# A change to a kernel

A Trainium2 kernel in raw Bass. Each change is traced through the code before it is run; then its result is given, and at the end why.

## The inputs

From the reference program:

~~~python
kernel_name = 'mk_gnn_preln_d2_gnn_r8_91cdb6'
~~~

The reference program's inputs, by name, type and shape:

~~~text
x: float32 [6250, 128]
src: int32 [206250]
dst: int32 [206250]
edge_attr_50: float32 [206250, 50]
edge_type_3: int32 [206250]
node_type_3: int32 [6250]
L0_gnn_emb_table: float32 [3, 128]
L0_gnn_W: float32 [3, 128, 128]
L0_gnn_att_src: float32 [3, 128]
L0_gnn_att_dst: float32 [3, 128]
L0_gnn_bias: float32 [3, 128]
L1_gnn_fW1: float32 [50, 128]
L1_gnn_fb1: float32 [128]
L1_gnn_fW2: float32 [128, 128]
L1_gnn_fb2: float32 [128]
L1_gnn_dW: float32 [128, 128]
L1_gnn_db: float32 [128]
L1_gnn_uW1: float32 [128, 128]
L1_gnn_ub1: float32 [128]
L1_gnn_uW2: float32 [128, 128]
L1_gnn_ub2: float32 [128]
~~~

## The kernel

This version passes the check below. Parts that the changes do not touch are left out, as marked.

~~~python
import numpy as np
import concourse.bass as bass
from concourse import mybir
from contextlib import ExitStack
N, D, NT, RBF = 6250, 128, 3, 50
E = 206250
P = 128
CH = 6
UE = CH * P
SL = 6
NU = -(-E // (UE * SL)) * SL
TURNS = NU // SL
EP = NU * UE
W = 32
KEYS = NT * W
# ... lines 16 to 18 left out
GN = G * P
NP = TILES * P
NW = NP + W
PASSES = NP // W
ROW = 132
# ... lines 24 to 26 left out
STEP = 2.0 ** 50
# ... lines 28 to 31 left out
def gather(eng, out, table, idx, done):
    eng.indirect_dma_start(out=out, out_offset=None, in_=table[:, :],
                           in_offset=bass.IndirectOffsetOnAxis(ap=idx, axis=0)).then_inc(done, 16)
class Held:
    def __init__(self, nc, ctx):
        sb = lambda name, shape, dt=fp32: ctx.enter_context(nc.sbuf_tensor(name, shape, dt))
# ... lines 38 to 43 left out
        self.iota = c[:, 4 * P:4 * P + KEYS]
        self.kind = c[:, 4 * P + KEYS:]
        self.rows_w = sb("rows_w", [P, NT, 64])
        self.dst = sb("dst", [P, NU, CH], u16)
        self.key = sb("key", [P, NU, CH], bf16)
        self.ubase = sb("ubase", [P, NU])
        self.base = sb("base", [P, NU])
# ... lines 51 to 71 left out
def prepare(nc, h, a, acc, state, typ, table):
    with ExitStack() as ctx:
        sb = lambda name, shape, dt=fp32: ctx.enter_context(nc.sbuf_tensor("pr_" + name, shape, dt))
        pb = lambda name, n=1024: ctx.enter_context(nc.psum_tensor("pr_" + name, [P, n], fp32))
        sem = lambda name: ctx.enter_context(nc.semaphore("pr_" + name))
        raw = sb("raw", [P, NU, CH], i32)
# ... lines 78 to 80 left out
        score = sb("score", [P, 2 * NT])
# ... lines 82 to 86 left out
        (cst_in, dst_in, typ_in, w_in, att_in, emb_in, nt_in) = (sem(k) for k in "cst_in dst_in typ_in w_in att_in emb_in nt_in".split())
        x_in, out_done, rows_free = ([sem(f"{k}{s}") for s in range(2)] for k in ("x_in", "out_done", "rows_free"))
        (s_lims, s_dst, s_turned, s_cols, s_spread, s_steps, s_weights, s_score, s_const, s_filled, s_onehot, s_emb, s_stats, s_var, s_dev,
         s_inv, s_shift, s_relu, s_feat, s_turn, s_xt, s_scores, s_acc, s_as, s_begun, s_blank) = (sem(k) for k in (
# ... lines 91 to 93 left out
        def _(sp):
            def types(g):
                sp.dma_start(nt_i[:, :], a["node_type_3"][0:1, bass.ds(g * GN, GN)].to_broadcast([3, GN])).then_inc(nt_in, 16)
# ... lines 97 to 100 left out
            sp.dma_start(raw[:, :, :], a["dst"][:, :, :]).then_inc(dst_in, 16)
            sp.dma_start(x[:, 1, :, :], a["x"][1, :, :, :]).then_inc(x_in[1], 16)
            sp.dma_start(wt[:, :, :], a["w_t"][:, :, :]).then_inc(w_in, 16)
# ... lines 104 to 108 left out
            sp.wait_ge(s_dst, 2)
            sp.dma_start(raw[:, :, :], a["edge_type_3"][:, :, :]).then_inc(typ_in, 16)
# ... lines 111 to 120 left out
        def _(pool):
            pool.sem_inc(rows_free[0], 1)
            pool.sem_inc(rows_free[1], 1)
# ... lines 124 to 128 left out
            def store(g, s, count, first):
                if not first:
                    pool.wait_ge(out_done[1 - s], 16 * count)
                    pool.sem_inc(rows_free[1 - s], 1)
                pool.wait_ge(s_feat, g + 1)
                pool.wait_ge(s_as, g + 1)
                pool.dma_start(table[bass.ds(g * GN, GN), :].rearrange("(t p) r -> p t r", p=P), rows[:, s, :, :]).then_inc(out_done[s], 16)
# ... lines 136 to 141 left out
        def _(pe):
# ... lines 143 to 161 left out
            pe.wait_ge(w_in, 16)
# ... lines 163 to 173 left out
            last.then_inc(s_turned, 1)
            turn(0, 0)
            embeddings(1)
            pe.wait_ge(s_score, 1)
# ... lines 178 to 197 left out
        def _(act):
            def finish_group(g, s):
                act.wait_ge(s_xt, g + 1)
                nc.scalar.copy(acc[:, :, bass.ds(g * GN, GN)], xt[:, :].unsqueeze(1).to_broadcast([P, NT, GN])).then_inc(s_acc, 1)
                act.wait_ge(s_scores, g + 1)
                nc.scalar.copy(rows[:, s, :, D:D + NT], ps_s[:, 8:8 + NT * G].rearrange("p (t k) -> p t k", k=NT)).then_inc(s_as, 1)
            def group(g, s, first):
                act.wait_ge(s_var, g + 1)
                nc.scalar.activation(dev[:, :], moments[:, :, 1], ACT.Sqrt, bias=eps[:, :]).then_inc(s_dev, 1)
# ... lines 207 to 216 left out
        def _(dve):
            def normalised(g, s, count, first):
# ... lines 219 to 221 left out
                nc.vector.tensor_tensor(rows[:, s, :, 0:D], relu[:, :, :], ps_e[:, 0:GN].rearrange("p (t f) -> p t f", t=G), ALU.add).then_inc(s_feat, 1)
            def turned(g, first):
                dve.wait_ge(s_turn, g + 1)
                if not first:
                    dve.wait_ge(s_acc, g)
                    dve.wait_ge(s_scores, g)
                nc.vector.tensor_copy(xt[:, :], ps_x[:, 0:GN]).then_inc(s_xt, 1)
            def group(g, s, count, before, first=False):
# ... lines 230 to 234 left out
                nc.vector.tensor_scalar(nt1h[:, :], nt_i[:, :], h.kind[0:3, :], None, ALU.is_equal).then_inc(s_onehot, 1)
# ... lines 236 to 240 left out
                dve.sem_inc(s_begun, 1)
# ... lines 242 to 247 left out
                nc.vector.scalar_tensor_tensor(out=shift[:, :], in0=moments[:, :, 0], scalar=-1.0, in1=inv[:, :],
                                               op0=ALU.mult, op1=ALU.mult).then_inc(s_shift, 1)
# ... lines 250 to 258 left out
            nc.vector.tensor_reduce(out=lim[:, 0, :], in_=raw[:, :, :], op=ALU.min, axis=AX.X).then_inc(s_dst, 1)
            nc.vector.tensor_reduce(out=lim[:, 1, :], in_=raw[:, :, :], op=ALU.max, axis=AX.X).then_inc(s_lims, 1)
            nc.vector.tensor_copy(h.dst[:, :, :], raw[:, :, :]).then_inc(s_dst, 1)
            dve.wait_ge(s_weights, 1)
            nc.vector.tensor_copy(score[:, :], ps_s[:, 0:2 * NT]).then_inc(s_score, 1)
            dve.wait_ge(s_score, 1)
            dve.wait_ge(s_blank, 1)
            nc.vector.tensor_copy(h.rows_w[:, :, 0], score[:, NT:2 * NT])
            nc.vector.tensor_tensor(h.rows_w[:, :, 32], score[:, 0:NT], score[:, NT:2 * NT], ALU.add)
            group(1, 1, 0, (0, 0, True))
            dve.wait_ge(s_turned, 1)
# ... lines 270 to 273 left out
            nc.vector.tensor_copy(typ[:, :, :], raw[:, :, :])
# ... lines 275 to 280 left out
            nc.vector.tensor_copy(h.ubase[:, :], ps_l[:, 0:NU]).then_inc(s_steps, 1)
            dve.wait_ge(s_steps, 1)
            nc.vector.tensor_tensor(span[:, :], ps_l[:, 512:512 + NU], h.ubase[:, :], ALU.subtract).then_inc(s_steps, 1)
# ... lines 284 to 287 left out
            nc.vector.tensor_scalar(h.wide[:, :], top[:, :], W - 0.5, None, ALU.is_gt).then_inc(s_steps, 1)
            dve.wait_ge(s_steps, 4)
            nc.vector.tensor_scalar(h.narrow[:, :], h.wide[:, :], -1.0, 1.0, ALU.mult, ALU.add)
            nc.vector.tensor_scalar(h.passes[:, :], h.wide[:, :], PASSES - 1.0, 1.0, ALU.mult, ALU.add)
            turned(g, False)
STEPS = 8
def start_pass(nc, dve, h, r, steps, key_ready, begun, rel, typ=None, less_key=None):
    done = [0]
    def link(ins):
        done[0] += 1
        ins.then_inc(steps, 1)
        dve.wait_ge(steps, r * STEPS + done[0])
    link(nc.vector.tensor_tensor(h.base[:, :], h.ubase[:, :], h.narrow[:, :].to_broadcast([P, NU]), ALU.mult))
    link(nc.vector.tensor_tensor(h.base[:, :], h.base[:, :], h.sweep[:, :].to_broadcast([P, NU]), ALU.add))
    nc.vector.tensor_copy(h.base_i[:, :], h.base[:, :])
    link(nc.vector.tensor_tensor(rel, h.dst[:, :, :], h.base[:, :].unsqueeze(2).to_broadcast([P, NU, CH]), ALU.subtract))
    link(nc.vector.scalar_tensor_tensor(out=h.sweep[:, :], in0=h.wide[:, :], scalar=float(W), in1=h.sweep[:, :], op0=ALU.mult, op1=ALU.add))
    link(nc.vector.tensor_scalar(h.key[:, :, :], rel, -0.5, None, ALU.is_gt))
    link(nc.vector.scalar_tensor_tensor(out=h.key[:, :, :], in0=rel, scalar=W - 0.5, in1=h.key[:, :, :], op0=ALU.is_lt, op1=ALU.mult))
    if typ is not None:
        link(nc.vector.scalar_tensor_tensor(out=rel, in0=typ[:, :, :], scalar=float(W), in1=rel, op0=ALU.mult, op1=ALU.add))
    link(nc.vector.scalar_tensor_tensor(out=rel, in0=rel, scalar=1.0, in1=h.key[:, :, :], op0=ALU.add, op1=ALU.mult))
    if typ is None:
        done[0] += 1
        dve.sem_inc(steps, 1)
    assert done[0] == STEPS
    if less_key is not None:
        nc.vector.tensor_scalar(less_key, rel, -1.0, -STEP, ALU.add, ALU.mult).then_inc(key_ready, 1)
    else:
        nc.vector.tensor_scalar(h.key[:, :, :], rel, -1.0, None, ALU.add).then_inc(key_ready, 1)
    dve.wait_ge(key_ready, r + 1)
    dve.sem_inc(begun, 1)
def pass_count(eng, h):
    return eng.value_load(h.passes[0:1, 0:1], min_val=1, max_val=PASSES)
def bases(nc, engine, h, first, count):
    return nc.values_load_multi_w_load_instructions(h.base_i[0:1, bass.ds(first, count)], engines=[engine],
                                                    min_val=0, max_val=N,
                                                    skip_runtime_bounds_check_because="a destination is a node, a padding edge's is N")[1]
# ... lines 326 to 329 left out
LOAD = 3
LOADS = SL // LOAD
def first_indices(sp, a, idx, idx_in):
    for v in range(LOADS):
        sp.dma_start(idx[v][:, :], a["src"][v, :, 0:P // 2, :]).then_inc(idx_in[v], 16)
def load_indices(sp, a, h, idx, idx_in, gathered, landed, also=lambda r, i, v: None):
    def read(r, i, v):
        for s in range(v * LOAD, v * LOAD + LOAD):
            sp.wait_ge(gathered[s % XS], GI * (PER * (r * TURNS + i) + s // XS + 1))
    passes = pass_count(sp, h)
    with sp.Fori(0, passes) as r:
        with sp.Fori(0, TURNS - 1) as i:
            for v in range(LOADS):
                also(r, i, v)
                read(r, i, v)
                sp.dma_start(idx[v][:, :],
                             a["src"][bass.ds((i + 1) * LOADS + v, 1), :, 0:P // 2, :].rearrange("u o p c -> (u o) p c")).then_inc(idx_in[v], 16)
        for v in range(LOADS):
            also(r, TURNS - 1, v)
            read(r, TURNS - 1, v)
            sp.dma_start(idx[v][:, :], a["src"][v, :, 0:P // 2, :]).then_inc(idx_in[v], 16)
    for v in range(LOADS):
        sp.wait_ge(idx_in[v], 16 * (passes * TURNS + 1))
    sp.sem_inc(landed, 1)
def gather_units(pool, h, table, xg, width, idx, idx_in, gathered, xg_free, pool_turn):
    with pool.Fori(0, pass_count(pool, h)) as r:
        with pool.Fori(0, TURNS) as i:
            for s in range(SL):
                if s % LOAD == 0:
                    pool.wait_ge(idx_in[s // LOAD], 16 * (r * TURNS + i + 1))
                pool.wait_ge(xg_free, (r * TURNS + i) * SL + s + 1)
                pool.sem_inc(pool_turn, 1)
                for c in range(CH):
                    k = s % LOAD * CH + c
                    gather(pool, xg[:, s % XS, c, 0:width], table, idx[s // LOAD][:, k:k + 1], gathered[s % XS])
XS = 6
PER = SL // XS
GI = 16 * CH
def attention_edges(nc, h, a, acc, state, typ, table, den, project):
    with ExitStack() as ctx:
        sb = lambda name, shape, dt=fp32: ctx.enter_context(nc.sbuf_tensor("ae_" + name, shape, dt))
        pb = lambda name, n=512: ctx.enter_context(nc.psum_tensor("ae_" + name, [P, n], fp32))
        sem = lambda name: ctx.enter_context(nc.semaphore("ae_" + name))
        idx = [sb(f"idx{v}", [P, LOAD * CH], i32) for v in range(LOADS)]
        xg = sb("xg", [P, XS, CH, ROW])
        oh3, pick = sb("oh3", [P, CH, NT], bf16), sb("pick", [P, CH, NT])
        sc = sb("sc", [P, 2, CH])
        less_key = sb("less_key", [P, NU, CH])
        off = sb("off", [P, 2, CH, KEYS], bf16)
        e = sb("e", [P, 3, CH * KEYS])
        by_chunk = [e[:, q, :].rearrange("p (c k) -> p c k", c=CH) for q in range(3)]
        by_half = [e[:, q, :].rearrange("p (h k) -> p h k", h=2) for q in range(3)]
        rel = e[:, :, :].rearrange("p a k -> p (a k)")[:, 0:NU * CH].rearrange("p (u c) -> p u c", c=CH)
        upper = sb("upper", [P, CH * KEYS])
        high, high_k = sb("high", [P, KEYS]), sb("high_k", [KEYS, 1])
        rise = sb("rise", [64, 2, KEYS])
        ps_tz, ps_c, ps_m = pb("ps_tz"), pb("ps_c"), pb("ps_m")
        ps_a = [pb(f"ps_a{b}") for b in range(2)]
        ps_y = pb("ps_y", 1024)
        ps_z = ps_tz[:, P:P + KEYS]
        HALF = CH // 2 * KEYS
        scores = ps_y[:, :].rearrange("p (h k) -> p h k", h=2)[:, :, 0:HALF]
        less_max, rescale = ps_m[:, 0:KEYS], ps_m[:, KEYS:2 * KEYS]
        idx_in = [sem(f"idx_in{v}") for v in range(LOADS)]
# ... lines 394 to 402 stand in the diff
        def kv(ap):
            return ap.rearrange("p (t n) -> p t n", t=NT)
        @block.sync
        def _(sp):
            first_indices(sp, a, idx, idx_in)
            project.load(sp, a)
            load_indices(sp, a, h, idx, idx_in, gathered, landed)
            sp.wait_ge(merged, 1)
            for t in range(NT):
                sp.dma_start(den[:, t, :], state[64:65, t, 0:NP].rearrange("o (p c) -> o p c", p=P)).then_inc(den_out, 16)
            sp.wait_ge(den_out, 16 * NT)
        @block.gpsimd
        def _(pool):
            gather_units(pool, h, table, xg, ROW, idx, idx_in, gathered, xg_free, pool_turn)
        @block.scalar
        def _(act):
            act.sem_inc(row_out, NT)
            with act.Fori(0, GROUPS) as g:
                for t in range(NT):
                    act.wait_ge(row_ps, g * NT + t + 1)
                    for k in range(2):
                        last = nc.scalar.copy(state[0:64, t, bass.ds(g * GN + k * (GN // 2), GN // 2)], row_banks[t][k][0:64, 0:GN // 2])
                    last.then_inc(row_out, 1)
            with act.Fori(0, pass_count(act, h)) as r:
                def exps(n, s):
                    act.wait_ge(s_sub, n)
                    nc.scalar.activation(e[:, s % 3, :], e[:, s % 3, :], ACT.Exp).then_inc(s_e, 1)
                def rescales(n):
                    act.wait_ge(s_less, n)
                    nc.scalar.activation(rescale, rescale, ACT.Exp).then_inc(s_rescale, 1)
                def uppers(n):
                    act.wait_ge(s_masked, n)
                    nc.scalar.activation(upper[:, :].rearrange("p (h k) -> p h k", h=2), scores, ACT.Relu, scale=1.0 - SLOPE).then_inc(s_upper, 1)
                def raw(n, s, fresh):
                    if not fresh:
                        act.wait_ge(s_leaky, n - 1)
                    act.wait_ge(s_dst, n)
                    act.wait_ge(s_score, n)
                    for c in range(CH):
                        last = nc.scalar.activation(scores[:, c // 3, c % 3 * KEYS:(c % 3 + 1) * KEYS], ps_c[:, 0:KEYS], ACT.Identity,
                                                    bias=sc[:, s % 2, c:c + 1])
                    last.then_inc(s_raw, 1)
# ... lines 445 to 452 stand in the diff
                        lag1, lag2 = not (first and s < 1), not (first and s < 2)
                        if lag2:
                            rescales(n - 2)
                        if lag1:
                            uppers(n - 1)
                        if lag2:
                            exps(n - 2, s - 2)
                        elsewhere(s, i * SL + s)
                        raw(n, s, first and s == 0)
                act.wait_ge(key_ready, r + 1)
                turns(act, turn)
                n = (r + 1) * NU
                rescales(n - 1)
                uppers(n)
                exps(n - 1, SL - 2)
                rescales(n)
                exps(n, SL - 1)
        @block.tensor
        def _(pe):
            pe.sem_inc(xg_free, XS)
            with pe.Fori(0, GROUPS) as g:
                for t in range(NT):
                    pe.wait_ge(row_out, g * NT + t + 1)
                    for k in range(2):
                        last = nc.tensor.matmul(row_banks[t][k][0:64, 0:GN // 2], h.rows_w[:, t, :],
                                                acc[:, t, bass.ds(g * GN + k * (GN // 2), GN // 2)], start=True, stop=True)
# ... lines 479 to 481 left out
            pe.wait_ge(rise_zero, 1)
            with pe.Fori(0, pass_count(pe, h)) as r:
                def sums(n, s, fresh):
                    pe.wait_ge(s_e, n)
                    if not fresh:
                        pe.wait_ge(s_den, n - 2)
                    for c in range(CH):
                        last = nc.tensor.matmul(ps_a[s % 2][:, 0:KEYS], xg[:, s % XS, c, 0:D], by_chunk[s % 3][:, c, :], start=(c == 0), stop=(c == CH - 1))
                    last.then_inc(xg_free, 1)
                def totals(n, s, chunks):
                    for c in chunks:
                        last = nc.tensor.matmul(ps_a[s % 2][64:65, KEYS:2 * KEYS], h.ones[:, 0:1], by_chunk[s % 3][:, c, :], start=(c == 0), stop=(c == CH - 1))
                    if CH - 1 in chunks:
                        last.then_inc(s_sum, 1)
                def turned(n):
                    pe.wait_ge(s_high, n)
                    nc.tensor.transpose(ps_tz[0:KEYS, 0:P], high[:, :], h.ident).then_inc(s_turned, 1)
                def targets(n, base, fresh):
                    if not fresh:
                        pe.wait_ge(s_raw, n - 1)
                    nc.tensor.matmul(kv(ps_c[:, 0:KEYS]), h.ones[0:1, :], state[0:1, :, bass.ds(base, W)], start=True, stop=True).then_inc(s_dst, 1)
                def highest_row(n):
                    pe.wait_ge(s_highk, n)
                    nc.tensor.matmul(ps_z[0:65, 0:KEYS], high_k[:, :].to_broadcast([KEYS, 65]), h.ident[0:KEYS, 0:KEYS],
                                     start=True, stop=True).then_inc(s_z, 1)
                def maxima(n):
                    pe.wait_ge(s_rise, n)
                    nc.tensor.matmul(ps_m[:, 0:2 * KEYS], h.less_row32[0:64, :], rise[:, :, :].rearrange("p a k -> p (a k)"),
                                     start=True, stop=True).then_inc(s_less, 1)
                def turn(i, first):
                    base = bases(nc, mybir.EngineType.PE, h, i * SL, SL)
                    for s in range(SL):
# ... lines 514 to 523 left out
                        targets(n, base[s], first and s == 0)
                        if lag2:
                            sums(n - 2, s - 2, first and s < 4)
                        if lag1:
                            turned(n - 1)
                pe.wait_ge(key_ready, r + 1)
                pe.sem_inc(begun, 1)
                turns(pe, turn)
                n = (r + 1) * NU
# ... lines 533 to 535 left out
                sums(n - 1, SL - 2, False)
                turned(n)
                highest_row(n)
                totals(n - 1, SL - 2, range(CH))
                maxima(n)
                sums(n, SL - 1, False)
                totals(n, SL - 1, range(CH))
        @block.vector
        def _(dve):
            nc.vector.memset(rise[:, :, :], 0.0).then_inc(rise_zero, 1)
            with dve.Fori(0, pass_count(dve, h)) as r:
                def types(unit):
                    of = typ[:, bass.ds(unit, 1), :].rearrange("p o c -> p (o c)")
                    nc.vector.tensor_tensor(oh3[:, :, :], of.unsqueeze(2).to_broadcast([P, CH, NT]),
                                            h.iota[:, 0:NT].unsqueeze(1).to_broadcast([P, CH, NT]), ALU.is_equal).then_inc(s_oh, 1)
                def score(n, s, i):
                    dve.wait_ge(gathered[s % XS], GI * (PER * (r * TURNS + i) + s // XS + 1))
                    dve.wait_ge(s_oh, n)
                    nc.vector.tensor_tensor(pick[:, :, :], oh3[:, :, :], xg[:, s % XS, :, D:D + NT], ALU.mult).then_inc(s_pick, 1)
# ... lines 555 to 561 stand in the diff
                def leaky(n, s):
                    dve.wait_ge(s_upper, n)
                    nc.vector.scalar_tensor_tensor(out=by_half[s % 3], in0=scores, scalar=SLOPE, in1=upper[:, :].rearrange("p (h k) -> p h k", h=2),
                                                   op0=ALU.mult, op1=ALU.add).then_inc(s_leaky, 1)
                def highest(n, s):
                    dve.wait_ge(s_leaky, n)
                    nc.vector.tensor_reduce(out=high[:, :], in_=by_chunk[s % 3].rearrange("p c k -> p k c"), op=ALU.max, axis=AX.X).then_inc(s_high, 1)
# ... lines 569 to 604 stand in the diff
                    if weigh:
                        highest_key(n - 2)
                    if look:
# ... lines 608 to 622 stand in the diff
                def turn(i, first):
                    back = 0 if first else 3
                    base = bases(nc, mybir.EngineType.DVE, h, i * SL - back, SL - 1 + back)
                    for s in range(SL):
                        step((r * TURNS + i) * SL + s + 1, s, i, i * SL + s, lambda k: base[s + back - k],
                             [k for k in range(4) if not first or k <= s], first)
                start_pass(nc, dve, h, r, steps, key_ready, begun, rel, typ, less_key[:, :, :])
                with dve.If(r < 1), dve.Fori(0, GROUPS) as g:
                    dve.wait_ge(row_out, NT * g + 2 * NT)
                    own = state[32:33, :, bass.ds(g * GN, GN)]
                    nc.vector.scalar_tensor_tensor(out=own, in0=own, scalar=SLOPE, in1=own, op0=ALU.mult, op1=ALU.max).then_inc(row_max, 1)
                turns(dve, turn)
# ... lines 635 to 641 stand in the diff
    def __init__(self, nc, ctx):
        sb = lambda name, shape: ctx.enter_context(nc.sbuf_tensor("pj_" + name, shape, fp32))
        self.w, self.dw = sb("w", [P, NT, D]), sb("dw", [P, D])
        self.loaded = ctx.enter_context(nc.semaphore("pj_loaded"))
    def load(self, sp, a):
        sp.dma_start(self.w[:, :, :], a["L0_gnn_W"].rearrange("t i o -> i t o")).then_inc(self.loaded, 16)
        sp.dma_start(self.dw[:, :], a["L1_gnn_dW"][:, :]).then_inc(self.loaded, 16)
class Sources:
    def __init__(self, nc, ctx):
        self.idx = [ctx.enter_context(nc.sbuf_tensor(f"ce_idx{v}", [P, LOAD * CH], i32)) for v in range(LOADS)]
        self.idx_in = [ctx.enter_context(nc.semaphore(f"ce_idx_in{v}")) for v in range(LOADS)]
HALVES = ((0, 4), (4, G))
def finish_attention(nc, h, a, acc, den, rden, table, y, project, sources):
    with ExitStack() as ctx:
        sb = lambda name, shape, dt=fp32: ctx.enter_context(nc.sbuf_tensor("fa_" + name, shape, dt))
        pb = lambda name: ctx.enter_context(nc.psum_tensor("fa_" + name, [P, 1024], fp32))
        sem = lambda name: ctx.enter_context(nc.semaphore("fa_" + name))
        r, bias, total, db = sb("r", [P, NT, NP // P]), sb("bias", [P, NT, D]), sb("total", [P, 2, D]), sb("db", [P, D])
        inv_den, att = sb("inv_den", [P, 2, NT, GN]), sb("att_sum", [P, 2, NT, GN])
        x, relu, hd = sb("x", [P, 3, G, D]), sb("relu", [P, 2, G, D]), sb("hd", [P, 2, G, D])
# ... lines 662 to 664 left out
        ps_o, ps_h, ps_m = [pb(f"ps_o{s}") for s in range(2)], pb("ps_h"), pb("ps_m")
        x_in, d_in, stored = ([sem(f"{k}{s}") for s in range(n)] for k, n in (("x_in", 3), ("d_in", 2), ("stored", 2)))
        (s_inverted, rden_out, biases_in, epsilon, s_bias, s_xb, s_att, s_out, s_x1, s_stats, s_var,
         s_dev, s_inv, s_shift, s_relu, s_y, s_turned, s_ht, s_hd, s_hdc) = (sem(k) for k in (
             "inverted rden_out biases_in eps bias xb att out x1 stats var dev inv shift relu y "
             "turned ht hd hdc").split())
        block = ctx.enter_context(nc.Block())
        @block.sync
        def _(sp):
            def load_den(g):
                if g > 1:
                    sp.wait_ge(s_att, g - 1)
                sp.dma_start(inv_den[:, g % 2, :, :], rden[:, g * GN:(g + 1) * GN].rearrange("(o t) n -> o t n", o=1).to_broadcast([P, NT, GN])).then_inc(d_in[g % 2], 16)
# ... lines 678 to 681 left out
            sp.dma_start(bias[:, :, :], a["L0_gnn_bias"].rearrange("(o t) f -> o t f", o=1).to_broadcast([P, NT, D])).then_inc(biases_in, 16)
            sp.dma_start(db[:, :], a["L1_gnn_db"].rearrange("(o f) -> o f", o=1).to_broadcast([P, D])).then_inc(biases_in, 16)
# ... lines 684 to 688 left out
            first_indices(sp, a, sources.idx, sources.idx_in)
# ... lines 690 to 695 left out
        def _(pool):
            def add_bias(g):
                pool.wait_ge(x_in[g % 3], 16 * (g // 3) + 16)
                nc.gpsimd.tensor_tensor(x[:, g % 3, :, :], x[:, g % 3, :, :], total[:, 1, :].unsqueeze(1).to_broadcast([P, G, D]), ALU.add).then_inc(s_xb, 1)
            def add_relu(g):
                for k in range(2):
                    pool.wait_ge(s_relu, 2 * g + k + 1)
                nc.gpsimd.tensor_tensor(y[:, g, :, :], x[:, g % 3, :, :], relu[:, g % 2, :, :], ALU.add).then_inc(s_y, 1)
            def store(g):
                pool.wait_ge(s_hdc, g + 1)
                pool.dma_start(table[g * GN:(g + 1) * GN, :].rearrange("(t p) r -> p t r", p=P), hd[:, g % 2, :, :]).then_inc(stored[g % 2], 16)
            pool.wait_ge(s_bias, 2)
# ... lines 708 to 719 left out
        def _(pe):
# ... lines 721 to 732 left out
            def turn(g):
                for k, (a0, a1) in enumerate(HALVES):
# ... lines 735 to 739 left out
                    last.then_inc(s_turned, 1)
# ... lines 741 to 760 left out
        def _(act):
            act.wait_ge(epsilon, 1)
            for g in range(GROUPS):
                act.wait_ge(s_var, g + 1)
                nc.scalar.activation(dev[:, :], moments[:, :, 1], ACT.Sqrt, bias=eps[:, :]).then_inc(s_dev, 1)
# ... lines 766 to 768 left out
                for a0, a1 in HALVES:
                    for j in range(a0, a1):
                        last = nc.scalar.activation(relu[:, g % 2, j, :], x[:, g % 3, j, :], ACT.Relu, bias=shift[:, j:j + 1], scale=inv[:, j:j + 1])
                    last.then_inc(s_relu, 1)
                for k, (a0, a1) in enumerate(HALVES):
                    act.wait_ge(s_turned, 2 * g + k + 1)
# ... lines 775 to 778 left out
        def _(dve):
            def normalise_sums(g):
# ... lines 781 to 783 left out
                nc.vector.tensor_tensor(att[:, g % 2, :, :], acc[:, :, g * GN:(g + 1) * GN], inv_den[:, g % 2, :, :], ALU.mult).then_inc(s_att, 1)
            def store_messages(g):
# ... lines 786 to 788 left out
                nc.vector.tensor_tensor(hd[:, g % 2, :, :], ps_m[:, 0:GN].rearrange("p (t f) -> p t f", t=G),
                                        db[:, :].unsqueeze(1).to_broadcast([P, G, D]), ALU.add).then_inc(s_hdc, 1)
            def group(g):
# ... lines 792 to 794 left out
                nc.vector.tensor_tensor(xf, xf, ps_o[g % 2][:, 0:GN], ALU.add).then_inc(s_x1, 1)
# ... lines 796 to 806 left out
                nc.vector.scalar_tensor_tensor(out=shift[:, :], in0=moments[:, :, 0], scalar=-1.0, in1=inv[:, :],
                                               op0=ALU.mult, op1=ALU.mult).then_inc(s_shift, 1)
# ... lines 809 to 812 left out
            nc.vector.reciprocal(r[:, :, :], den[:, :, :]).then_inc(s_inverted, 1)
            nc.vector.memset(eps[:, :], EPS).then_inc(epsilon, 1)
            dve.wait_ge(biases_in, 32)
            nc.vector.tensor_tensor(total[:, 0, :], bias[:, 0, :], bias[:, 1, :], ALU.add).then_inc(s_bias, 1)
            dve.wait_ge(s_bias, 1)
            nc.vector.tensor_tensor(total[:, 1, :], total[:, 0, :], bias[:, 2, :], ALU.add).then_inc(s_bias, 1)
            normalise_sums(0)
            normalise_sums(1)
            for g in range(GROUPS):
                group(g)
            store_messages(GROUPS - 1)
def convolution_edges(nc, h, a, acc, update, table, sources):
    with ExitStack() as ctx:
        sb = lambda name, shape, dt=fp32: ctx.enter_context(nc.sbuf_tensor("ce_" + name, shape, dt))
        pb = lambda name, n=1024: ctx.enter_context(nc.psum_tensor("ce_" + name, [P, n], fp32))
        sem = lambda name: ctx.enter_context(nc.semaphore("ce_" + name))
        H = UE // 2
        fw1, fb1, fw2, fb2 = sb("fw1", [RBF, D]), sb("fb1", [D, 1]), sb("fw2", [D, D]), sb("fb2", [P, D])
        xg = sb("xg", [P, XS, CH, D])
        ea = sb("ea", [RBF, LOADS, LOAD * UE])
        hid = sb("hid", [P, 2, UE])
        msg = sb("msg", [P, 3, CH, D])
        hot = sb("hot", [P, 3, CH, W])
        rel = sb("rel", [P, NU, CH])
        ps_h = pb("ps_h")
        ps_f = [pb(f"ps_f{b}") for b in range(2)]
        ps_a = [pb(f"ps_a{b}", 512) for b in range(2)]
# ... lines 840 to 847 stand in the diff
            sp.dma_start(fw1[:, :], a["L1_gnn_fW1"][:, :]).then_inc(w_in, 16)
            sp.dma_start(fb1[:, :], a["L1_gnn_fb1"].rearrange("(f o) -> f o", o=1)).then_inc(w_in, 16)
            sp.dma_start(fw2[:, :], a["L1_gnn_fW2"][:, :]).then_inc(w_in, 16)
            sp.dma_start(fb2[:, :], a["L1_gnn_fb2"].rearrange("(o f) -> o f", o=1).to_broadcast([P, D])).then_inc(w_in, 16)
            update.load(sp, a)
            def attributes(r, i, v):
                sp.wait_ge(s_hid, (r * TURNS + i) * SL + LOAD * (v + 1))
                sp.dma_start(ea[:, v, :],
                             a["edge_attr_50"][:, 0:10, bass.ds((i * LOADS + v) * LOAD * UE, LOAD * UE)]).then_inc(ea_in[v], 16)
            load_indices(sp, a, h, sources.idx, sources.idx_in, gathered, sem_landed, attributes)
        @block.scalar
        def _(act):
            act.wait_ge(w_in, 64)
            with act.Fori(0, pass_count(act, h)) as r:
                def turn(i, first):
                    for s in range(SL):
                        n, b = (r * TURNS + i) * SL + s + 1, s % 2
                        act.wait_ge(s_hid, n + XS)
                        if not (first and s < 2):
                            act.wait_ge(s_flt, n - 2)
                        nc.scalar.activation(hid[:, b, :].rearrange("p (k e) -> p k e", k=2), ps_h[:, :].rearrange("p (k e) -> p k e", k=2)[:, :, 0:H],
                                             ACT.Silu, bias=fb1[:, :]).then_inc(s_act, 1)
                turns(act, turn)
        @block.gpsimd
        def _(pool):
            gather_units(pool, h, table, xg, D, sources.idx, sources.idx_in, gathered, s_msg, pool_turn)
        @block.tensor
        def _(pe):
            pe.sem_inc(s_hid, XS)
            pe.wait_ge(w_in, 64)
            with pe.Fori(0, pass_count(pe, h)) as r:
                def filters(n, s, fresh):
                    b = s % 2
                    pe.wait_ge(s_act, n)
                    if not fresh:
                        pe.wait_ge(s_msg, n - 2 + XS)
                    for c in range(CH):
                        last = nc.tensor.matmul(ps_f[b][:, c * D:(c + 1) * D], hid[:, b, c * P:(c + 1) * P], fw2[:, :], start=True, stop=True)
                    last.then_inc(s_flt, 1)
                def sums(n, s, fresh):
                    if not fresh:
                        pe.wait_ge(s_acc, n - 2)
                    pe.wait_ge(s_msg, n + XS)
                    for c in range(CH):
                        last = nc.tensor.matmul(ps_a[s % 2][:, 0:W], msg[:, s % 3, c, :], hot[:, s % 3, c, :], start=(c == 0), stop=(c == CH - 1))
                    last.then_inc(s_sum, 1)
                def turn(i, first):
                    for s in range(SL):
                        n = (r * TURNS + i) * SL + s + 1
                        if not (first and s < 1):
                            pe.wait_ge(s_act, n - 1)
# ... lines 899 to 902 left out
                            last = nc.tensor.matmul(ps_h[:, k * 512:k * 512 + H], fw1[:, :], ea[:, s // LOAD, q:q + H], start=True, stop=True)
                        last.then_inc(s_hid, 1)
                        if not (first and s < 1):
                            filters(n - 1, (s - 1) % SL, first and s < 3)
                        if not (first and s < 3):
                            sums(n - 3, (s - 3) % SL, first and s < 5)
                turns(pe, turn)
                n = (r + 1) * NU
                filters(n, SL - 1, False)
                for s in range(3):
                    sums(n - 2 + s, SL - 3 + s, False)
        @block.vector
        def _(dve):
            dve.sem_inc(s_msg, XS)
            nc.vector.memset(h.sweep[:, :], 0.0).then_inc(cleared, 1)
            nc.vector.memset(acc[:, :], 0.0).then_inc(cleared, 1)
            dve.wait_ge(cleared, 2)
            dve.wait_ge(w_in, 64)
            with dve.Fori(0, pass_count(dve, h)) as r:
# ... lines 922 to 928 stand in the diff
                    nc.vector.tensor_tensor(filt, filt, fb2[:, :].unsqueeze(1).to_broadcast([P, CH, D]), ALU.add).then_inc(s_bias, 1)
                    dve.wait_ge(s_bias, n)
                    dve.wait_ge(gathered[s % XS], GI * count)
                    nc.vector.tensor_tensor(msg[:, s % 3, :, :], filt, xg[:, s % XS, :, :], ALU.mult).then_inc(s_msg, 1)
                def merge(n, s, base, fresh):
                    dve.wait_ge(s_sum, n)
                    if not fresh:
                        dve.wait_ge(s_acc, n - 1)
                    win = bass.ds(base, W)
                    nc.vector.tensor_tensor(acc[:, win], acc[:, win], ps_a[s % 2][:, 0:W], ALU.add).then_inc(s_acc, 1)
                def turn(i, first):
                    back = 0 if first else 4
                    base = bases(nc, mybir.EngineType.DVE, h, i * SL - back, SL - 4 + back)
                    for s in range(SL):
                        t = r * TURNS + i
                        n, v = t * SL + s + 1, (s - 1) % SL
                        if not (first and s < 4):
                            merge(n - 4, (s - 4) % SL, base[s + back - 4], first and s == 4)
# ... lines 947 to 949 left out
                start_pass(nc, dve, h, r, steps, key_ready, begun, rel[:, :, :])
                turns(dve, turn)
                n = (r + 1) * NU
                base = bases(nc, mybir.EngineType.DVE, h, NU - 4, 4)
                merge(n - 3, SL - 4, base[0], False)
                one_hot(NU - 1, SL - 1)
                messages(n, SL - 1, PER * TURNS * (r + 1))
                for s in range(1, 4):
                    merge(n - 3 + s, SL - 4 + s, base[s], False)
                dve.wait_ge(s_acc, n)
class Update:
    def __init__(self, nc, ctx):
        sb = lambda name, shape: ctx.enter_context(nc.sbuf_tensor("up_" + name, shape, fp32))
        self.w1, self.b1, self.w2, self.b2 = sb("w1", [D, D]), sb("b1", [D, 1]), sb("w2", [D, D]), sb("b2", [P, D])
        self.loaded = ctx.enter_context(nc.semaphore("up_loaded"))
    def load(self, sp, a):
# ... lines 966 to 968 left out
        sp.dma_start(self.b2[:, :], a["L1_gnn_ub2"].rearrange("(o f) -> o f", o=1).to_broadcast([P, D])).then_inc(self.loaded, 16)
def finish(nc, h, acc, update, y, out):
    with ExitStack() as ctx:
        sb = lambda name, shape, dt=fp32: ctx.enter_context(nc.sbuf_tensor("fi_" + name, shape, dt))
        pb = lambda name: ctx.enter_context(nc.psum_tensor("fi_" + name, [P, 1024], fp32))
        sem = lambda name: ctx.enter_context(nc.semaphore("fi_" + name))
        hid = sb("hid", [P, 2, GN])
        ps_u, ps_y = [pb(f"ps_u{s}") for s in range(2)], [pb(f"ps_y{s}") for s in range(2)]
        (out_done, s_u, s_hid, s_v, s_bias, s_y) = (sem(k) for k in "out_done u hid v bias y".split())
# ... lines 978 to 987 left out
        def _(pe):
            def first_product(g, s):
                for k in range(2):
                    last = nc.tensor.matmul(ps_u[s][:, k * 512:k * 512 + half], update.w1[:, :],
                                            acc[:, bass.ds(g * GN + k * half, half)], start=True, stop=True)
                last.then_inc(s_u, 1)
            def second_product(g, s, fresh):
                pe.wait_ge(s_hid, g + 1)
                if not fresh:
                    pe.wait_ge(s_y, g - 1)
                for j in range(G):
                    last = nc.tensor.matmul(ps_y[s][:, j * P:(j + 1) * P], hid[:, s, j * P:(j + 1) * P], update.w2[:, :], start=True, stop=True)
# ... lines 1000 to 1011 left out
        def _(act):
            act.wait_ge(update.loaded, 64)
            def hidden(g, s, fresh):
# ... lines 1015 to 1017 left out
                nc.scalar.activation(hid[:, s, :].rearrange("p (k n) -> p k n", k=2), ps_u[s][:, :].rearrange("p (k n) -> p k n", k=2)[:, :, 0:half],
                                     ACT.Silu, bias=update.b1[:, :]).then_inc(s_hid, 1)
# ... lines 1020 to 1026 left out
        def _(dve):
            dve.wait_ge(update.loaded, 64)
            def add_bias(g):
                of = y[:, bass.ds(g, 1), :, :].rearrange("p o t f -> p (o t) f")
                nc.vector.tensor_tensor(of, of, update.b2[:, :].unsqueeze(1).to_broadcast([P, G, D]), ALU.add).then_inc(s_bias, 1)
            def add_update(g, s):
                dve.wait_ge(s_v, g + 1)
                dve.wait_ge(s_bias, g + 1)
                of = y[:, bass.ds(g, 1), :, :].rearrange("p o t f -> p (o t f)")
                nc.vector.tensor_tensor(of, of, ps_y[s][:, 0:GN], ALU.add).then_inc(s_y, 1)
# ... lines 1037 to 1042 left out
def program(nc, a, out):
# ... lines 1044 to 1046 left out
    with ExitStack() as ctx:
        h = Held(nc, ctx)
        sums = ctx.enter_context(nc.sbuf_tensor("sums", [P, NT, NW], fp32))
        den = ctx.enter_context(nc.sbuf_tensor("den", [P, NT, NP // P], fp32))
        project, sources = Project(nc, ctx), Sources(nc, ctx)
        with nc.sbuf_tensor("state", [P, NT, NW], fp32) as state, nc.sbuf_tensor("typ", [P, NU, CH], bf16) as typ:
# ... lines 1053 to 1089 left out
~~~

## The check

Each version is built for the chip and then run in the instruction-level simulator with its race detector on. The run must end, and the outputs must be finite and agree with the reference within bounds. A version can fail by a data race, a semaphore race, a deadlock, NaN or inf, wrong values, a read of memory that it has not written, or a refusal by the build. The simulator fills memory that was never written with NaN and refuses most reads of bytes that still belong to an earlier tile.

## Change 1, to the kernel above

~~~diff
--- before.py
+++ after.py
@@ -394,9 +394,9 @@
         gathered = [sem(f"gathered{s}") for s in range(XS)]
         landed, xg_free, pool_turn, steps, key_ready, begun, rise_zero = (
             sem(k) for k in "landed xg_free pool_turn steps key_ready begun rise_zero".split())
-        (s_oh, s_pick, s_score, s_off, s_dst, s_raw, s_masked, s_upper, s_leaky, s_high, s_turned, s_highk, s_z, s_new, s_rise, s_max,
-         s_less, s_rescale, s_sub, s_e, s_sum, s_scaled, s_dscaled, s_acc, s_den) = (sem("s_" + k) for k in (
-             "oh pick score off dst raw masked upper leaky high turned highk z new rise max less rescale sub e sum scaled dscaled acc den").split())
+        (s_oh, s_pick, s_score, s_dst, s_raw, s_masked, s_upper, s_leaky, s_high, s_turned, s_highk, s_z, s_new, s_rise,
+         s_less, s_rescale, s_sub, s_e, s_sum, s_scaled, s_den) = (sem("s_" + k) for k in (
+             "oh pick score dst raw masked upper leaky high turned highk z new rise less rescale sub e sum scaled den").split())
         row_ps, row_out, row_max, merged, den_out = (sem(k) for k in "row_ps row_out row_max merged den_out".split())
         row_banks = (ps_a[0][:, :], ps_a[1][:, :]), (ps_y[:, 0:512], ps_y[:, 512:1024]), (ps_c[:, :], ps_m[:, :])
         block = ctx.enter_context(nc.Block())
@@ -445,8 +445,7 @@
                 def elsewhere(s, unit):
                     keys = less_key[:, bass.ds(unit, 1), :].rearrange("p o c -> p (o c)")
                     for c in range(CH):
-                        last = nc.scalar.activation(off[:, s % 2, c, :], h.iota, ACT.Square, bias=keys[:, c:c + 1], scale=STEP)
-                    last.then_inc(s_off, 1)
+                        nc.scalar.activation(off[:, s % 2, c, :], h.iota, ACT.Square, bias=keys[:, c:c + 1], scale=STEP)
                 def turn(i, first):
                     for s in range(SL):
                         n = (r * TURNS + i) * SL + s + 1
@@ -555,7 +554,6 @@
                     dve.wait_ge(s_pick, n)
                     nc.vector.tensor_reduce(out=sc[:, s % 2, :], in_=pick[:, :, :], op=ALU.add, axis=AX.X).then_inc(s_score, 1)
                 def mask(n, s):
-                    dve.wait_ge(s_off, n)
                     dve.wait_ge(s_raw, n)
                     nc.vector.scalar_tensor_tensor(out=scores, in0=off[:, s % 2, :, :].rearrange("p (h c) k -> p h (c k)", h=2), scalar=-1.0,
                                                    in1=scores, op0=ALU.mult, op1=ALU.add).then_inc(s_masked, 1)
@@ -569,36 +567,34 @@
                 def highest_key(n):
                     dve.wait_ge(s_turned, n)
                     nc.vector.tensor_reduce(out=high_k[:, :], in_=ps_tz[0:KEYS, 0:P], op=ALU.max, axis=AX.X).then_inc(s_highk, 1)
-                def raise_max(n, base, fresh):
+                def raise_max(n, base):
                     m = state[32:33, :, bass.ds(base, W)]
                     new, fall = rise[32:33, 0, :], rise[32:33, 1, :]
-                    if not fresh:
-                        dve.wait_ge(s_max, n - 1)
                     dve.wait_ge(s_z, n)
                     nc.vector.tensor_tensor(kv(new), kv(ps_z[32:33, 0:KEYS]), m, ALU.max).then_inc(s_new, 1)
                     dve.wait_ge(s_new, n)
                     nc.vector.tensor_tensor(kv(fall), kv(new), m, ALU.subtract).then_inc(s_rise, 1)
                     dve.wait_ge(s_rise, n)
-                    nc.vector.tensor_tensor(m, m, kv(new), ALU.max).then_inc(s_max, 1)
+                    nc.vector.tensor_tensor(m, m, kv(new), ALU.max)
                 def subtract(n, s):
                     dve.wait_ge(s_rescale, n)
                     nc.vector.tensor_tensor(by_chunk[s % 3], by_chunk[s % 3], less_max.unsqueeze(1).to_broadcast([P, CH, KEYS]),
                                             ALU.add).then_inc(s_sub, 1)
-                def scale(n, base, fresh):
+                def scale(n, base, fresh, final):
                     win = bass.ds(base, W)
                     if not fresh:
-                        dve.wait_ge(s_acc, n - 1)
-                    nc.vector.tensor_tensor(acc[:, :, win], acc[:, :, win], kv(rescale), ALU.mult).then_inc(s_scaled, 1)
-                    if not fresh:
                         dve.wait_ge(s_den, n - 1)
-                    nc.vector.tensor_tensor(state[64:65, :, win], state[64:65, :, win], kv(ps_m[64:65, KEYS:2 * KEYS]), ALU.mult).then_inc(s_dscaled, 1)
-                def add_sums(n, s, base):
+                    nc.vector.tensor_tensor(acc[:, :, win], acc[:, :, win], kv(rescale), ALU.mult)
+                    last = nc.vector.tensor_tensor(state[64:65, :, win], state[64:65, :, win], kv(ps_m[64:65, KEYS:2 * KEYS]), ALU.mult)
+                    if final:
+                        last.then_inc(s_scaled, 1)
+                def add_sums(n, s, base, final):
                     b = s % 2
                     win = bass.ds(base, W)
-                    dve.wait_ge(s_scaled, n)
+                    if final:
+                        dve.wait_ge(s_scaled, r + 1)
                     dve.wait_ge(s_sum, n)
-                    nc.vector.tensor_tensor(acc[:, :, win], acc[:, :, win], kv(ps_a[b][:, 0:KEYS]), ALU.add).then_inc(s_acc, 1)
-                    dve.wait_ge(s_dscaled, n)
+                    nc.vector.tensor_tensor(acc[:, :, win], acc[:, :, win], kv(ps_a[b][:, 0:KEYS]), ALU.add)
                     nc.vector.tensor_tensor(state[64:65, :, win], state[64:65, :, win], kv(ps_a[b][64:65, KEYS:2 * KEYS]), ALU.add).then_inc(s_den, 1)
                 def step(n, s, i, unit, base, stages, fresh):
                     look, chain, weigh, merge = (k in stages for k in range(4))
@@ -608,15 +604,15 @@
                         types(unit)
                         score(n, s, i)
                     if weigh:
-                        raise_max(n - 2, base(2), fresh and s == 2)
+                        raise_max(n - 2, base(2))
                     if chain:
                         mask(n - 1, s - 1)
                     if weigh:
                         subtract(n - 2, s - 2)
                     if merge:
-                        add_sums(n - 3, s - 3, base(3))
+                        add_sums(n - 3, s - 3, base(3), i is None and s == 2)
                     if weigh:
-                        scale(n - 2, base(2), fresh and s == 2)
+                        scale(n - 2, base(2), fresh and s == 2, i is None and s == 1)
                     if chain:
                         leaky(n - 1, s - 1)
                         highest(n - 1, s - 1)
@@ -635,7 +631,6 @@
                 base = bases(nc, mybir.EngineType.DVE, h, NU - 3, 3)
                 for s in range(3):
                     step((r + 1) * NU + s + 1, s, None, None, lambda k: base[s + 3 - k], range(s + 1, 4), False)
-                dve.wait_ge(s_acc, (r + 1) * NU)
                 dve.wait_ge(s_den, (r + 1) * NU)
             dve.sem_inc(merged, 1)
 class Project:
@@ -840,8 +835,8 @@
         sem_landed = sem("landed")
         gathered = [sem(f"gathered{s}") for s in range(XS)]
         ea_in = [sem(f"ea_in{v}") for v in range(LOADS)]
-        (w_in, pool_turn, steps, key_ready, begun, cleared, s_hid, s_act, s_flt, s_bias, s_hot, s_msg, s_sum, s_acc) = (
-            sem("c_" + k) for k in "w_in pool_turn steps key_ready begun cleared hid act flt bias hot msg sum acc".split())
+        (w_in, pool_turn, steps, key_ready, begun, cleared, s_hid, s_act, s_flt, s_bias, s_msg, s_sum, s_acc) = (
+            sem("c_" + k) for k in "w_in pool_turn steps key_ready begun cleared hid act flt bias msg sum acc".split())
         block = ctx.enter_context(nc.Block())
         @block.sync
         def _(sp):
@@ -922,7 +917,7 @@
                 def one_hot(unit, s):
                     keys = h.key[:, bass.ds(unit, 1), :].rearrange("p o c -> p (o c)")
                     nc.vector.tensor_tensor(hot[:, s % 3, :, :], h.iota[:, 0:W].unsqueeze(1).to_broadcast([P, CH, W]),
-                                            keys.unsqueeze(2).to_broadcast([P, CH, W]), ALU.is_equal).then_inc(s_hot, 1)
+                                            keys.unsqueeze(2).to_broadcast([P, CH, W]), ALU.is_equal)
                 def messages(n, s, count):
                     filt = ps_f[s % 2][:, 0:CH * D].rearrange("p (c f) -> p c f", c=CH)
                     dve.wait_ge(s_flt, n)
~~~

### Trace

1. Hunks in order.
 - Hunk 1: `s_off`, `s_max`, `s_dscaled`, `s_acc` leave the attention names and key string.
 - Hunk 2: `elsewhere` on ScalarE writes `off[:, s % 2, c, :]` with no increment.
 - Hunk 3: `mask` on VectorE loses `dve.wait_ge(s_off, n)`.
 - Hunk 4: `raise_max` loses the `s_max` wait and increment (row 32 of `state`, `rise`). `scale` waits only on `s_den`, and increments `s_scaled` only when `final`. `add_sums` waits on `s_scaled` only when `final`, at `r + 1`.
 - Hunk 5: the calls pass `i is None and s == 2` to `add_sums` and `i is None and s == 1` to `scale`.
 - Hunk 6: the end-of-pass `s_acc` wait goes; the `s_den` wait stays.
 - Hunks 7 and 8: `s_hot` leaves the convolution; `one_hot` writes `hot` with no increment.

2. Names first. The attention tuple has 14 names up to `s_rise` and 7 from `s_less`. The string gives oh, pick, score, dst, raw, masked, upper, leaky, high, turned, highk, z, new, rise, then less, rescale, sub, e, sum, scaled, den: 21 in the same order. The convolution tuple has 13 names and its string 13, in order; `s_acc` survives there with its own waits. No printed line uses a removed name. `s_scaled` keeps its name with a new count (one per pass), so a wait elsewhere at the old count would hang; the printed PE and ACT helpers hold none. Lines 514-523 and 533-535 are left out and cannot be checked.

3. Does `mask(n)` see a finished `off`? ScalarE at trip n runs `elsewhere(s, i * SL + s)` and then `raw(n, ...)`, whose last activation increments `s_raw`. The Trainium skill's PSUM page calls the ScalarE queue strict FIFO and says that an engine-attached update fires on completion, so `s_raw` reaching n follows the six `off` writes. The printed code leans on this within `raw` itself, where only `last` of six increments. For n=1, `mask(1)` runs at step s=1 behind `dve.wait_ge(s_raw, n)` with n=1. That wait closes the read.

4. Can ScalarE overwrite `off[s % 2]` too early? At trip n=3 (s=2) it writes slot 0, read by `mask(1)`. Before that, `uppers(2)` waits `s_masked` >= 2, and `mask(1)` increments it earlier. At s=0 of a middle turn slot 0 was last read for the unit two back (SL is 6, so parity continues), again behind `uppers(n-1)`. In a new pass the first two trips skip this, but `act.wait_ge(key_ready, r + 1)` comes after VectorE finished the previous pass. The reuse is ordered.

5. `raise_max(n)` reads `m`, which `raise_max(n-1)` wrote, and the windows may overlap. Is the write finished, now that `s_max` is gone? The Trainium skill warns that VectorE does not make a same-engine read-after-write safe without a wait, so one must be found. Take the first turn with n the trip: at s=2, `raise_max(1)` writes `m`; then `mask(2)`, `subtract(1)`, `scale(1)`, `leaky(2)`, `highest(2)`. `highest` has `dve.wait_ge(s_leaky, n)`, and `leaky(2)` was issued after the `m` write on the FIFO engine. The queue cannot pass that wait until `leaky(2)` has completed. At s=3 `raise_max(2)` is therefore safe. Every main step with weigh has chain too (s=2 gives stages 0,1,2; a middle trip all four).

6. The tail steps have stages `range(s + 1, 4)`: s=0 has 1,2,3; s=1 has 2,3; s=2 has 3. The `raise_max` at tail s=0 is followed by `leaky` and `highest`, so the one at s=1 is covered. After s=1 the next `m` access is in the next pass, past `dve.wait_ge(s_den, (r + 1) * NU)`, whose last increment follows the `m` write. The reuse of `rise[32:33, 0, :]`, which the third instruction reads, has the same cover. PE's read of `rise` in `maxima` was never behind `s_max`, so that ordering is untouched. Nothing is left open on row 32.

7. `scale(n)` reads and writes `acc` after `add_sums(n-1)`. In a middle step VectorE issues `add_sums(n-3)` (acc add, then den add with `s_den`) and then `scale(n-2)`, which waits `s_den` >= n-3. For trip 10: adds for unit 7, wait `s_den` >= 7, scale unit 8. The acc add precedes the den add in the queue, so reaching 7 means both landed. The den product has the same wait before it. The fresh case (s=2) has no earlier add in its pass, and the previous pass ended with the `s_den` wait.

8. `add_sums(n)` reads what `scale(n)` wrote one step earlier; is the absent `s_scaled` wait replaced? `mask` is issued before `scale`, so `s_upper` does not cover it. `leaky`, however, is issued after `scale`, and `highest` waits for `leaky`. At s=2 fresh: scale(1), leaky(2), the wait on `s_leaky` >= 2, then s=3 `add_sums(1)`. The last main step does likewise, which covers tail s=0, and tail s=0 has chain, which covers the add at s=1.

9. Tail s=1 has weigh and no chain: `scale((r+1)*NU)` runs, then `add_sums` for that unit at s=2 with nothing between. Here n at s=1 is (r+1)*NU+2, so n-2 is the last unit, and its flag `i is None and s == 1` is true. The den product, the later of the two, increments `s_scaled`; at s=2 the wait is `s_scaled` >= r+1. Pass 0 gives 1 against 1, pass 1 gives 2 against 2. Both products are covered, and no other printed increment can meet that wait.

10. Other engines near these buffers: `sums` on PE waits `s_den` >= n-2 before rewriting `ps_a[s % 2]`, and the den add still follows the acc read of that bank. `maxima(n)` rewrites `ps_m` after `s_rise` >= n, which comes from a VectorE instruction issued after `scale(n-1)` read `rescale`. The `merged` increment follows the wait for `s_den`, whose last bump comes after every acc and row-64 write. So the lost `s_acc` wait at the pass end costs nothing.

11. Convolution: PE `sums` reads `hot` behind `pe.wait_ge(s_msg, n + XS)`. In the tail `one_hot(NU - 1, SL - 1)` is issued before `messages`, whose product increments `s_msg`, so the FIFO covers it. The order inside `turn` is in lines 947-949, left out. For reuse, the step that writes slot (n-1)%3 has run `merge(n-4, ...)`, which waits `s_sum` >= n-4, the previous reader of that slot. That stands as before.

12. The operands, shapes and engines are the old ones; the flags are Python booleans at trace time, and `r + 1` is a wait value of the kind already used. No memory is added.

13. Weighing: every removed wait has a later completion on the same in-order engine that is still awaited. The riskiest access is `add_sums` reading `acc` after an unsignalled `scale`; `dve.wait_ge(s_leaky, n)` in `highest` closes it in the loop and `dve.wait_ge(s_scaled, r + 1)` closes it in the tail. What remains is a hidden use of `s_scaled`, or `one_hot` placed after `messages`, in the lines left out. The forecast is a pass.

Verdict before the run: it passes the check (chance of passing: 92 in 100).

### Result

The version passed the check. It also gave the right result on a Trainium2 chip.

## Why change 1 passed

A near version failed with a data race:

~~~text
RaceCondition: Single-core race (core 0)
READ(sums) without proper synchronization with prior op WRITE(sums) which is DVE instruction #4217, but this READ is only synchronized with DVE instructions through #4216.
Prior Instruction I-2734 : DVE TensorTensor out=[dt.float32@sums_set:R[DVE_tmp_2737][[18912, 128], [6304, 3], [1, 32]]] in=[dt.float32@sums_set:R[DVE_tmp_2737][[18912, 128], [6304, 3], [1, 32]], dt.float32@ae_ps_m_set+96:[[512, 128], [1, 96]]] op=AluOpType.mult 
[cut]
~~~

From that version to this one (the hunks that bear on the fault; 5 others are left out):

~~~diff
--- before.py
+++ after.py
@@ -392,9 +393,9 @@
         idx_in = [sem(f"idx_in{v}") for v in range(LOADS)]
         gathered = [sem(f"gathered{s}") for s in range(XS)]
-        landed, xg_free, steps, key_ready, begun, rise_zero = (
-            sem(k) for k in "landed xg_free steps key_ready begun rise_zero".split())
+        landed, xg_free, pool_turn, steps, key_ready, begun, rise_zero = (
+            sem(k) for k in "landed xg_free pool_turn steps key_ready begun rise_zero".split())
         (s_oh, s_pick, s_score, s_dst, s_raw, s_masked, s_upper, s_leaky, s_high, s_turned, s_highk, s_z, s_new, s_rise,
-         s_less, s_rescale, s_sub, s_e, s_sum, s_den) = (sem("s_" + k) for k in (
-             "oh pick score dst raw masked upper leaky high turned highk z new rise less rescale sub e sum den").split())
+         s_less, s_rescale, s_sub, s_e, s_sum, s_scaled, s_den) = (sem("s_" + k) for k in (
+             "oh pick score dst raw masked upper leaky high turned highk z new rise less rescale sub e sum scaled den").split())
         row_ps, row_out, row_max, merged, den_out = (sem(k) for k in "row_ps row_out row_max merged den_out".split())
         row_banks = (ps_a[0][:, :], ps_a[1][:, :]), (ps_y[:, 0:512], ps_y[:, 512:1024]), (ps_c[:, :], ps_m[:, :])
@@ -580,13 +581,17 @@
                     nc.vector.tensor_tensor(by_chunk[s % 3], by_chunk[s % 3], less_max.unsqueeze(1).to_broadcast([P, CH, KEYS]),
                                             ALU.add).then_inc(s_sub, 1)
-                def scale(n, base, fresh):
+                def scale(n, base, fresh, final):
                     win = bass.ds(base, W)
                     if not fresh:
                         dve.wait_ge(s_den, n - 1)
                     nc.vector.tensor_tensor(acc[:, :, win], acc[:, :, win], kv(rescale), ALU.mult)
-                    nc.vector.tensor_tensor(state[64:65, :, win], state[64:65, :, win], kv(ps_m[64:65, KEYS:2 * KEYS]), ALU.mult)
-                def add_sums(n, s, base):
+                    last = nc.vector.tensor_tensor(state[64:65, :, win], state[64:65, :, win], kv(ps_m[64:65, KEYS:2 * KEYS]), ALU.mult)
+                    if final:
+                        last.then_inc(s_scaled, 1)
+                def add_sums(n, s, base, final):
                     b = s % 2
                     win = bass.ds(base, W)
+                    if final:
+                        dve.wait_ge(s_scaled, r + 1)
                     dve.wait_ge(s_sum, n)
                     nc.vector.tensor_tensor(acc[:, :, win], acc[:, :, win], kv(ps_a[b][:, 0:KEYS]), ALU.add)
@@ -606,7 +611,7 @@
                         subtract(n - 2, s - 2)
                     if merge:
-                        add_sums(n - 3, s - 3, base(3))
+                        add_sums(n - 3, s - 3, base(3), i is None and s == 2)
                     if weigh:
-                        scale(n - 2, base(2), fresh and s == 2)
+                        scale(n - 2, base(2), fresh and s == 2, i is None and s == 1)
                     if chain:
                         leaky(n - 1, s - 1)
~~~

`scale` multiplies a window of `acc` and `add_sums` for that unit reads it one step later. The rule comes from a skill page and from the message: on VectorE, issue order does not make a same-engine read-after-write safe.

In the main steps, and in the tail step with s == 0, `leaky` and `highest` follow `scale`. `highest` waits on `s_leaky`, so the in-order engine has finished the products before the next step. The tail step with s == 1 has stages 2 and 3 only: `scale` runs last, with no chain behind it. There `last.then_inc(s_scaled, 1)` and `dve.wait_ge(s_scaled, r + 1)` close the gap, once per pass. The den product is the later of the two, so its increment covers the `acc` product too.

The near version lacked that pair. Its message reports a READ of `sums` not synchronized with DVE instruction #4217, an `AluOpType.mult` on `sums` with `ae_ps_m` as second input: the `acc` product in `scale`. Synchronization reached only #4216, which is likely the den add that `scale` awaits through `s_den`. The message does not name the loop step, but the tail step with s == 1 is the only one that runs `scale` without a chain behind it, and the printed repair orders that step's products alone.

The trace in hindsight. Step 9 decided it: it found the tail step with no chain and the `s_scaled` pair, and steps 3 to 8, 10 and 11 dealt with the rest.

Two details are false. Step 4 says that in a new pass "the first two trips skip this", but `lag1` is false only for s == 0, so the second trip does run `uppers(n - 1)`; only the first trip skips it. The other is in step 11: "the step that writes slot (n-1)%3". The reader it names, the sums of unit n-4, uses slot (n-5)%3, which is (n-2)%3. For n = 5 that is slot 0, not 1. The wait it cites, `merge(n-4, ...)`, fits the corrected slot.

Step 11 also rested on left-out lines for the order of `one_hot` and `messages`, and step 2 for uses of `s_scaled`. The pass settles that no hidden wait hangs and that the checker saw no race on `hot`.

To carry over. When per-step semaphores between VectorE instructions are dropped because a later awaited instruction covers them, walk the drain steps too: a step that skips the covering instruction needs its own wait or an explicit drain, unless another wait covers it before the next conflicting access.
